# A change to a kernel

A Trainium2 kernel in Tile. Each change is traced through the code before it is run; then its result is given, and at the end why.

## The inputs

The reference program's inputs, by name, type and shape:

~~~text
x: float32 [8, 512, 256]
itok_B_0_7: int32 [8]
condB_tauraws: float32 [8]
cond_256: float32 [8, 64]
condB_bn2: float32 [8]
cond_1024: float32 [8, 256]
L0_cond_weight: float32 [8, 256, 256]
L0_cond_bias: float32 [8, 256]
L0_attn_Wq: float32 [256, 256]
L0_attn_Wk: float32 [256, 256]
L0_attn_Wv: float32 [256, 256]
L0_attn_Wo: float32 [256, 256]
L0_attn_G1: float32 [256, 16]
L0_attn_G2: float32 [16, 256]
L0_attn_gamma: float32 [256]
L0_attn_beta: float32 [256]
L0_attn_theta: float32 [16, 1, 16]
L0_cond2_tau_ctx: float32 []
L0_cond2_Wg: float32 [256, 512]
L0_cond2_bg: float32 [256]
L0_cond2_Wn1: float32 [64, 256]
L0_cond2_bn1: float32 [64]
L0_cond2_Wsoma: float32 [256, 256]
L0_cond2_bsoma: float32 [256]
L0_cond2_Wtemp: float32 [256, 256]
L0_cond2_btemp: float32 [256]
L0_cond2_Wout: float32 [256, 256]
L0_cond2_gamma: float32 [256]
L0_cond2_beta: float32 [256]
L0_ffn_w_gate: float32 [1024, 256]
L0_ffn_w_up: float32 [1024, 256]
L0_ffn_w_down: float32 [256, 1024]
~~~

## The kernel

This version passes the check below. Parts that the changes do not touch are left out, as marked.

~~~python
import heapq
import math
from contextlib import ExitStack
import concourse.bass as bass
import concourse.tile as tile
from concourse import mybir
from concourse.masks import make_identity
from concourse._compat import with_exitstack
F32 = mybir.dt.float32
BF = mybir.dt.bfloat16
I32 = mybir.dt.int32
AF = mybir.ActivationFunctionType
ALU = mybir.AluOpType
AX = mybir.AxisListType
P = 128
EPS = 1e-5
MAGIC = 12582912.0
CH = 32
TWO_PI_1 = 6.28125
TWO_PI_2 = 0.001934051513671875
TWO_PI_3 = 1.2556659146e-06
INV_TWO_PI = 0.15915494309189535
HALF_PI = 1.5707963267948966
PI_BELOW = 3.1415925
class Job:
    def __init__(self, engine, rank, made, cost, late):
        self.engine, self.rank, self.made, self.cost, self.late = engine, rank, made, cost, late
        self.waits, self.then, self.done, self.start = 0, [], False, None
class Plan:
    MATMULS = {"ptr": 0.069, "po": 0.028, "pg": 0.125, "pgt": 0.26, "pm": 0.26, "phq": 0.069, "pcq": 0.069}
    TABLES = {AF.Gelu: 1, AF.Silu: 2, AF.Exp: 3, AF.Ln: 4, AF.Sin: 2}
    HOP = 0.09
    def __init__(self):
        self.now = 0.0
        self.count = 0
        self.events = []
        self.rank = (0, 0)
        self.queue = []
        self.ready = {e: [] for e in ("vector", "scalar", "gpsimd", "sync")}
        self.busy = dict.fromkeys(("tensor", "vector", "scalar", "gpsimd", "sync"), False)
        self.order = {e: [] for e in self.busy}
        self.uses = {}
        self.pitch = {}
        self.before = {}
        self.table = 0
        self.port = {"vector": 0.0, "gpsimd": 0.0}
        self.tiling = None
        self.idle_from = self.warm = self.transfers = 0.0
    def span(self, ap):
        (row, rows), *rest = ap.ap
        pitch = self.pitch.get(ap.name, row)
        part, lo = divmod(ap.offset, pitch)
        return part, part + row // pitch * (rows - 1) + 1, lo, lo + sum(abs(step) * (n - 1) for step, n in rest) + 1
    def pending(self, ap, reads=False):
        p, q, lo, hi = self.span(ap)
        uses = self.uses[ap.name] = [u for u in self.uses.get(ap.name, ()) if not u[1].done]
        return [
            job for (a, b, c, d), job, write in uses if (write or reads) and a < q and p < b and c < hi and lo < d
        ]
    def left(self, tile):
        return all(u[1].done for u in self.uses.get(tile.name, ()))
    def follow(self, new, old):
        self.before[new.name] = [u[1] for u in self.uses.get(old.name, ()) if not u[1].done]
    def add(self, engine, op, args, kw, made):
        on_chip = lambda v: isinstance(v, bass.AP) and v.space != bass.MemoryType.DRAM
        outs = [v for v in (args[0] if args else kw["out"], kw.get("accum_out")) if isinstance(v, bass.AP)]
        ins = [v for v in [*args, *kw.values()] if on_chip(v) and not any(v is o for o in outs)]
        late = self.HOP
        if op == "dma_start":
            cost = 1.2 if "transpose" in kw else 0.45
            late = math.prod(outs[0].shape) * (4 if outs[0].dtype == F32 else 2) / (330e3 if ins else 240e3)
        else:
            cost = self.cost(engine, op, outs[0], ins, kw)
            if engine == "tensor":
                late = 0.2
        outs = [v for v in outs if on_chip(v)]
        psum = any(v.space == bass.MemoryType.PSUM for v in ins)
        job = Job(engine, (not psum, self.rank, self.count), made, cost, late)
        job.func = self.TABLES.get(args[2], 0) if op == "activation" else 0
        job.dma = op == "dma_start"
        wide = math.prod(outs[0].shape[1:]) > 1 if outs else False
        if engine == "vector":
            job.shared = wide and not psum and op in ("tensor_scalar", "tensor_copy", "memset")
        else:
            job.shared = wide and engine == "gpsimd" and op in ("tensor_tensor", "tensor_mul", "tensor_add", "tensor_copy")
        self.count += 1
        needs = {j for v in ins for j in self.pending(v)}
        for v in outs:
            needs.update(j for j in self.pending(v, reads=True) if not (job.dma and j.dma))
            needs.update(j for j in self.before.get(v.name, ()) if not j.done)
        if engine == "tensor":
            needs = {j for j in needs if j.engine != "tensor"}
        for v in ins:
            if v.space == bass.MemoryType.PSUM:
                needs.update(j for _, j, _ in self.uses.get(v.name, ()) if j.engine == engine and not j.done)
        for v in ins:
            self.uses.setdefault(v.name, []).append((self.span(v), job, False))
        for v in outs:
            self.uses.setdefault(v.name, []).append((self.span(v), job, True))
        job.waits = len(needs)
        for j in needs:
            j.then.append(job)
        if engine == "tensor":
            self.queue.append(job)
        elif not needs:
            heapq.heappush(self.ready[engine], (job.rank, job))
        self.begin(engine)
    def begin(self, engine):
        if self.busy[engine]:
            return
        if engine == "tensor":
            if not self.queue or self.queue[0].waits:
                return
            job = self.queue.pop(0)
            if self.now - self.idle_from > 2.0:
                self.warm = self.now + 3.5
            work = job.cost * (2.0 if self.now < self.warm else 1.0)
        else:
            if not self.ready[engine]:
                return
            job = heapq.heappop(self.ready[engine])[1]
            work = job.cost
            if engine == "scalar" and job.func and job.func != self.table:
                self.table = job.func
                work += 1.3
        if job.shared:
            other = {"vector": "gpsimd", "gpsimd": "vector"}[engine]
            work += max(self.port[other] - self.now, 0.0)
            self.port[engine] = self.now + work
        self.busy[engine] = True
        self.order[engine].append(job.made)
        end = self.now + work
        done = end + job.late
        if job.dma:
            self.transfers = max(self.transfers, self.now) + job.late
            done = max(self.transfers, self.now + 1.0) + 2.0
        job.start, job.end = self.now, end
        heapq.heappush(self.events, (end, 0, self.count, engine))
        self.count += 1
        heapq.heappush(self.events, (done, 1, self.count, job))
        self.count += 1
    def step(self):
        self.now, kind, _, what = heapq.heappop(self.events)
        if kind == 0:
            self.busy[what] = False
            if what == "tensor":
                self.idle_from = self.now
            self.begin(what)
            return
        what.done = True
        started = set()
        for job in what.then:
            job.waits -= 1
            if not job.waits:
                if job.engine != "tensor":
                    heapq.heappush(self.ready[job.engine], (job.rank, job))
                started.add(job.engine)
        for engine in started:
            self.begin(engine)
    def cost(self, engine, op, out, ins, kw):
        size = lambda ap: math.prod(ap.shape[1:])
        n = max(size(ap) for ap in [out] + ins)
        if engine == "tensor":
            rows, cols, n = ins[0].shape[0], size(ins[0]), size(out)
            rows, cols = ((32, 64, 128)[(v > 32) + (v > 64)] for v in (rows, cols))
            cycles = (2 if op == "transpose" else 4) if ins[0].dtype == F32 else 1
            work = max(n * cycles / 2400.0 * rows * cols / (P * P), 0.034)
            work = self.MATMULS.get(out.name.split("_")[0], work)
            change = 0.1 if (rows, cols) != self.tiling else 0.0
            self.tiling = rows, cols
            return work + change
        if engine == "vector":
            if op in ("tensor_scalar", "tensor_copy", "memset"):
                return 0.15 + 0.0006 * n
            return (0.1 + 0.00217 * n) if op == "tensor_tensor_scan" else 0.13 + 0.00108 * n
        if engine == "scalar":
            return 0.165 + 0.0009 * n + (0.2 if "accum_out" in kw else 0.0)
        if op in ("tensor_tensor", "memset", "iota", "tensor_mul", "tensor_add", "tensor_copy"):
            return 0.42 + 0.17 * n if n < 8 else 0.16 + 0.0023 * n
        return 0.2 + 0.05 * n if n < 8 else 0.3
    def keep(self, tc):
        info = mybir.DependencyInfo(mybir.DependencyClass.NoSync, mybir.DependencyReason.SCHED_ONLY)
        for engine in ("tensor", "vector", "scalar", "gpsimd"):
            for before, after in zip(self.order[engine], self.order[engine][1:]):
                tc.add_manual_dep(after.ins, before.ins.name, info, reason="order of issue")
class Engine:
    def __init__(self, plan, name, engine):
        self.plan, self.name, self.engine = plan, name, engine
    def __getattr__(self, op):
        issue = getattr(self.engine, op)
        def planned(*args, **kw):
            made = issue(*args, **kw)
            if op != "value_load":
                self.plan.add(self.name, op, args, kw, made)
            return made
        return planned
class Pool:
    def __init__(self, plan, pool, bufs):
        self.plan, self.pool, self.bufs, self.last = plan, pool, bufs, {}
    def tile(self, shape, dtype, tag=None, name=None):
        made = self.pool.tile(shape, dtype, tag=tag or name, name=name)
        self.plan.pitch[made.name] = math.prod(shape[1:])
        last = self.last.setdefault(tag or name, [])
        if len(last) == self.bufs:
            old = next((t for t in last if t.space == bass.MemoryType.PSUM and self.plan.left(t)), last[0])
            last.remove(old)
            self.plan.follow(made, old)
        last.append(made)
        return made
    def free(self, tag):
        last = self.last.get(tag, ())
        return self.bufs - len(last) + sum(self.plan.left(t) for t in last)
@with_exitstack
def adaln_attn_ffn_kernel(ctx: ExitStack, tc: tile.TileContext, a: dict, out: bass.AP):
    nc = tc.nc
    x = a["x"]
    B, T, C = x.shape
    NT = T // P
    KC = C // P
    NS = a["weightT"].shape[0]
    H, HD = 16, 16
    NG = 4
    D = a["blend"].shape[0]
    HN = a["wn1T"].shape[1]
    INNER = a["w_gateT"].shape[1]
    KI = INNER // P
    plan = Plan()
    engines = {n: Engine(plan, n, getattr(nc, n)) for n in ("tensor", "vector", "scalar", "gpsimd", "sync")}
    te, ve, ac, gp, sy = engines.values()
    def pool(name, bufs, **kw):
        return Pool(plan, ctx.enter_context(tc.tile_pool(name=name, bufs=bufs, **kw)), bufs)
    cp = pool("const", 1)
    ps = pool("ps", 4, space=bass.MemoryType.PSUM)
    ps_t = pool("ps_t", 1, space=bass.MemoryType.PSUM)
    p1, p2, p3, p4, p6 = (pool(f"p{n}", n) for n in (1, 2, 3, 4, 6))
    def bank(name, dtype=F32):
        return ps.tile([P, 512 if dtype == F32 else 1024], dtype, tag="ps", name=name)
    def four_banks(name):
        return ps_t.tile([P, 4, 512], F32, tag="ptr", name=name)
    def written(*aps):
        return not any(plan.pending(v) for v in aps)
    def needs(*aps, banks=1, four=False, when=lambda: True):
        return lambda: when() and written(*aps) and (ps_t.free("ptr") if four else ps.free("ps") >= banks)
    def paced(*aps):
        return lambda: written(*aps) and not plan.ready["vector"]
    ident = cp.tile([P, P], F32, name="ident")
    make_identity(nc, ident)
    ident_bf = cp.tile([P, P], BF, name="ident_bf")
    ve.tensor_copy(ident_bf, ident)
    ones = p1.tile([P, T // 2], F32, tag="h1", name="ones")[:, :P]
    ve.memset(ones, 1.0)
    minus_half = cp.tile([P, 1], F32, name="minus_half")
    ve.memset(minus_half, -0.5)
    first_silu = cp.tile([P, 1], F32, name="first_silu")
    ac.activation(first_silu, minus_half, AF.Silu)
    minus_magic = cp.tile([P, 1], F32, name="minus_magic")
    ve.memset(minus_magic, -MAGIC)
    causal = cp.tile([P, 64], F32, name="causal")
    for r in range(2):
        gp.affine_select(
            out=causal[64 * r : 64 * (r + 1), :],
            in_=ones[64 * r : 64 * (r + 1), :64],
            pattern=[[1, 64]],
            compare_op=ALU.is_ge,
            fill=0.0,
            base=0,
            channel_multiplier=-1,
        )
    own = cp.tile([P, 2, 2, HD], F32, name="own")
    ve.memset(own, 0.0)
    for j in range(4):
        ve.memset(own[32 * j : 32 * (j + 1), j // 2, j % 2, :], 1.0)
    sid_t = cp.tile([1, B], I32, name="sid_t")
    sy.dma_start(sid_t, a["sid"].rearrange("(o n) -> o n", o=1))
    def load_input(b):
        xs = p4.tile([P, NT, C], F32, tag="x", name=f"x_{b}")
        sy.dma_start(xs, x[b].rearrange("(t p) c -> p t c", p=P))
        sid = sy.value_load(sid_t[0:1, b : b + 1], min_val=0, max_val=NS - 1)
        wt = p1.tile([P, KC, C], F32, tag="wt", name=f"wt_{b}")
        sy.dma_start(
            wt,
            a["weightT"].rearrange("s (k p) o -> s p k o", p=P)[bass.ds(sid, 1)].rearrange("s p k o -> (s p) k o"),
        )
        bt = p2.tile([P, KC], F32, tag="bt", name=f"bt_{b}")
        sy.dma_start(bt, a["biasT"][bass.ds(sid, 1)].rearrange("s p k -> (s p) k"))
        return xs, wt, bt
    first_input = load_input(0)
    def load_w(name, src, eng=None):
        rows, cols = src.shape
        t = cp.tile([P, rows // P, cols], F32, name=name)
        (eng or sy).dma_start(t, src.rearrange("(k p) n -> p k n", p=P))
        return t
    def load_row(name, src):
        t = cp.tile([P, src.shape[0]], F32, name=name)
        sy.dma_start(t, src.partition_broadcast(P))
        return t
    theta_c = cp.tile([P, NG], F32, name="theta_c")
    ac.dma_start(theta_c, a["theta_c"])
    wkv = cp.tile([P, KC, 2, C], F32, name="wkv")
    for i, n in enumerate(("wk", "wv")):
        ac.dma_start(wkv[:, :, i, :], a[n].rearrange("(k p) n -> p k n", p=P))
    wq = load_w("wq", a["wq"], eng=ac)
    wo = load_w("wo", a["wo"])
    g1 = cp.tile([P, KC, 32], F32, name="g1")
    ve.memset(g1, 0.0)
    sy.dma_start(g1[:, :, :HD], a["g1"].rearrange("(k p) n -> p k n", p=P))
    g2 = cp.tile([64, C], F32, name="g2")
    ve.memset(g2, 0.0)
    for u in range(2):
        sy.dma_start(g2[32 * u : 32 * u + HD, :], a["g2"])
    gamma_a = load_row("gamma_a", a["gamma_a"])
    beta_a = load_row("beta_a", a["beta_a"])
    w = {}
    tau = p1.tile([P, D + 1], F32, tag="tau", name="tau")
    sy.dma_start(tau, a["taus"].partition_broadcast(P))
    blend = p1.tile([D, C], F32, tag="ends", name="blend")
    sy.dma_start(blend, a["blend"])
    raws = {}
    def load_raw(n, *places):
        rows, cols = a[n].shape
        half = rows // P // 2
        raws[n] = [
            place.tile([P, half * cols], F32, tag=tag, name=f"{n}_raw_{s}") for s, (place, tag) in enumerate(places)
        ]
        for s, raw in enumerate(raws[n]):
            sy.dma_start(
                raw.rearrange("p (k n) -> p k n", k=half), a[n].rearrange("(s k p) n -> s p k n", p=P, s=2)[s]
            )
# ... lines 329 to 332 left out
    w["wn2"] = cp.tile([P, D], F32, name="wn2")
    w["bn1"] = cp.tile([P, 1], F32, name="bn1")
# ... lines 335 to 338 left out
    for n in ("bsoma", "btemp"):
        w[n] = cp.tile([P, KC], F32, name=n)
# ... lines 341 to 347 left out
    def chunk(t):
        return slice(t * P, (t + 1) * P)
    diag = p1.tile([P, NG, P], F32, tag="tgate", name="diag")
    for g in range(NG):
        ve.tensor_scalar(diag[:, g, :], ident, theta_c[:, g : g + 1], None, ALU.mult)
    theta = bank("theta")
    te.matmul(theta, ones, diag.rearrange("p g n -> p (g n)"), start=True, stop=True)
    posn = p1.tile([P, NT], F32, tag="posn", name="posn")
    gp.iota(posn, pattern=[[P, NT]], base=0, channel_multiplier=1, allow_small_or_imprecise_dtypes=True)
    half_pi = cp.tile([P, 1], F32, name="half_pi")
    ve.memset(half_pi, HALF_PI)
    ang = p1.tile([P, NT, H * HD], F32, tag="og", name="ang")
    turns = p1.tile([P, NT, H * HD], F32, tag="x2T", name="turns")
    cs = cp.tile([P, NT, NG * P], F32, name="cs")
# ... lines 362 to 384 left out
    csT = cp.tile([P, NG, T], F32, name="csT")
    def turned_table():
        for g in range(NG):
            pt = bank(f"pcs_{g}")
            for t in range(NT):
                te.transpose(pt[:, t * P : (t + 1) * P], cs[:, t, g * P : (g + 1) * P], ident)
            ac.copy(csT[:, g, :], pt)
    vz_bufs = []
    for i in range(3):
        vz = cp.tile([P, 2, H // 2, 4, HD], F32, name=f"vz{i}")
        gp.memset(vz, 0.0)
        vz_bufs.append(vz)
    def layer_stats(src, mv_row):
        st = p3.tile([P, nc.vector.BN_STATS_DIM], F32, tag="bn", name="bn")
        ve.bn_stats(st, src)
        ve.bn_aggr(mv_row, st)
    def layer_rstd(mv, name):
        r = p2.tile([P, 2], F32, tag="rstd", name=name)
        gp.tensor_scalar(r, mv[:, :, 1], 4.0 * EPS, None, ALU.add)
        gp.tensor_tensor(r, r, minus_half.to_broadcast([P, 2]), ALU.pow)
        return r
    def attention(b, xs, wt, bt):
        x2s[b] = xs
        xT = p1.tile([P, KC, T], F32, tag="xT", name=f"xT_{b}")
        for k in range(KC):
            pt = bank(f"pxT_{b}_{k}")
            for t in range(NT):
                te.transpose(pt[:, chunk(t)], xs[:, t, chunk(k)], ident)
            ac.copy(xT[:, k, :], pt)
        yield needs(xT, wt, banks=2)
        yT = p1.tile([P, KC, T], F32, tag="yT", name=f"yT_{b}")
        for o in range(KC):
            py = bank(f"py_{b}_{o}")
            for k in range(KC):
                te.matmul(py, wt[:, k, chunk(o)], xT[:, k, :], start=k == 0, stop=k == KC - 1)
# ... lines 420 to 423 left out
        def project(t):
            tp, u = divmod(t, 2)
            pkv = bank(f"pkv_{b}_{t}")
            for k in range(KC):
                te.matmul(
                    pkv, yT[:, k, chunk(t)], wkv[:, k].rearrange("p e c -> p (e c)"), start=k == 0, stop=k == KC - 1
                )
            sg = p2.tile([P, H, HD], F32, tag="sg", name=f"sg_{b}_{t}")
            ac.activation(sg.rearrange("p h d -> p (h d)"), pkv[:, :C], AF.Silu)
            if u == 0:
                vzs[tp] = vz_bufs[(b * (NT // 2) + tp) % len(vz_bufs)]
                kTs[tp] = p2.tile([P, NG, 2 * P], F32, tag="kT", name=f"kT_{b}_{tp}")
            ac.copy(vzs[tp][:, u, :, 0:4:3, :], pkv[:, C:].rearrange("p (a e d) -> p a e d", e=2, d=HD))
            toks[t] = tok = p3.tile([P, NG * P], F32, tag="tok", name=f"ktok_{b}_{t}")
# ... lines 438 to 442 left out
        sqT = p1.tile([P, KC, T], F32, tag="xT", name=f"sqT_{b}")
        def queries(o):
            pq = bank(f"pq_{b}_{o}")
            for k in range(KC):
                te.matmul(pq, wq[:, k, chunk(o)], yT[:, k, :], start=k == 0, stop=k == KC - 1)
            ac.activation(sqT[:, o, :], pq, AF.Silu)
        def doubled(tp):
            half = slice(2 * P * tp, 2 * P * (tp + 1))
            qTs[tp] = qT = p2.tile([P, NG, 2 * P], F32, tag="qT", name=f"qT_{b}_{tp}")
            for e in range(2):
                for s in range(2):
                    sy.dma_start(qT[e::2, s::2, :], sqT[64 * s : 64 * (s + 1), :, half])
            gp.tensor_mul(qT, qT, csT[:, :, half])
        total = [None]
        sts = {}
        def turn(t):
            tp, u = divmod(t, 2)
            pt = bank(f"pkT_{b}_{t}")
            for g in range(NG):
                te.transpose(pt[:, chunk(g)], toks[t][:, chunk(g)], ident)
            ac.copy(kTs[tp][:, :, chunk(u)], pt.rearrange("p (g n) -> p g n", n=P))
        def states(t, tok):
            tp, u = divmod(t, 2)
            pst = [bank(f"pst_{b}_{t}_{r}")[:, :P].rearrange("p (g f) -> p g f", g=NG) for r in range(2)]
            for g in range(NG):
                for r, hh in ((0, 0), (1, 1), (0, 1), (1, 0)):
# ... lines 469 to 477 left out
            for r in range(2):
                c = 2 * t + r
                if c:
                    sts[c] = p6.tile([P, NG, 2, 2 * HD], F32, tag="st", name=f"st_{b}_{c}")
# ... lines 482 to 488 left out
                new = p3.tile([P, P], F32, tag="total", name=f"total_{b}_{c}")
# ... lines 490 to 496 left out
        def energies(tp, hh):
            kT, qT = kTs[tp], qTs[tp]
            pes = [bank(f"pe_{b}_{tp}_{2 * hh + e}").rearrange("p (g u n) -> p g u n", g=NG, u=2) for e in range(2)]
            for g in range(NG):
                for u in range(2):
# ... lines 502 to 507 left out
            for e in range(2):
                et = p4.tile([P, NG, 2, 64], F32, tag="et", name=f"et_{b}_{tp}_{2 * hh + e}")
# ... lines 510 to 515 left out
        def output(tp):
            qT, vz = qTs[tp], vzs[tp]
            po = [bank(f"po_{b}_{tp}_{r}")[:, :256].rearrange("p (h u n) -> p h u n", h=2, u=2) for r in range(2)]
            begun = set()
            def out(half, pair, u, r, *factors, last):
                q = 32 * pair
                te.matmul(po[r][q : q + 32, half, u, :], *factors, start=(r, q) not in begun, stop=last)
                begun.add((r, q))
# ... lines 524 to 532 left out
            for half in range(2):
                for u in range(2):
                    for e in range(2):
                        for turn in range(2):
                            for pair in range(4):
                                g, hh, r = 2 * half + pair // 2, pair % 2, (pair + turn) % 2
                                rows = slice(64 * r, 64 * (r + 1))
                                out(
# ... lines 541 to 545 left out
                                    ets[tp, hh, e][rows, g, u, :],
                                    last=half == 1 and u == 1 and e == 1,
                                )
            aTs[tp] = p2.tile([P, 2, 2 * P], F32, tag="aT", name=f"aT_{b}_{tp}")
            for r in range(2):
                ac.copy(aTs[tp].rearrange("p h (u r n) -> p h u r n", u=2, r=2)[:, :, :, r, :], po[r])
        def turned(t):
            yield needs(toks[t])
            turn(t)
            yield needs(toks[t], vzs[t // 2], banks=2)
            states(t, toks[t])
# ... lines 557 to 589 left out
        yield needs(yT)
        pg = bank(f"pg_{b}")[:64, : T // 2]
        for tp in range(NT // 2):
            for k in range(KC):
# ... lines 594 to 601 left out
        g1T = p1.tile([64, T // 2], F32, tag="g1T", name=f"g1T_{b}")
# ... lines 603 to 606 left out
        yield needs(g1T, banks=2)
        pgts = [bank(f"pgt_{b}_{r}").rearrange("p (u c) -> p u c", u=2) for r in range(2)]
        for tp in range(NT // 2):
            for u in range(2):
# ... lines 611 to 613 left out
        for r in range(2):
            gate = p2.tile([P, 2, C], F32, tag="gate", name=f"gate_{b}_{r}")
# ... lines 616 to 619 left out
        og = p1.tile([P, NT, C], F32, tag="og", name=f"og_{b}")
        for tp in range(NT // 2):
# ... lines 622 to 626 left out
            yield needs(aTs[tp])
            pw = bank(f"pw_{b}_{t}").rearrange("p (t c) -> p t c", t=2)
            for u in range(2):
                for k in range(KC):
# ... lines 631 to 633 left out
            mv = p2.tile([P, 2, 2], F32, tag="mv", name=f"mv_{b}_{t}")
# ... lines 635 to 648 left out
    def setup_cond2():
        ids = p1.tile([P, 1], I32, tag="ids", name="ids")
        gp.iota(ids, pattern=[[0, 1]], base=0, channel_multiplier=1)
        def of_ids(mask, scale, offset, name):
            part = p1.tile([P, 1], I32, tag="part", name=f"part_{name}")
            ve.tensor_scalar(part, ids, mask, None, ALU.bitwise_and)
            v = p1.tile([P, 1], F32, tag=name, name=name)
            ve.tensor_scalar(v, part, scale, offset, ALU.mult, ALU.add)
            return v
        place = of_ids(CH - 1, 1.0, 0.0, "place")
        left = of_ids(CH - 1, -1.0, float(CH - 1), "left")
        lag = p1.tile([P, CH], F32, tag="lag", name="lag")
        gp.iota(lag, pattern=[[1, CH]], base=0, channel_multiplier=0, allow_small_or_imprecise_dtypes=True)
        ve.tensor_scalar(lag, lag, place, None, ALU.subtract)
        within = p1.tile([P, CH], F32, tag="within", name="within")
# ... lines 664 to 671 left out
        own_trace = p1.tile([P, D], F32, tag="own_trace", name="own_trace")
        gp.iota(own_trace, pattern=[[1, D]], base=0, channel_multiplier=0, allow_small_or_imprecise_dtypes=True)
        ve.tensor_scalar(own_trace, own_trace, trace, None, ALU.is_equal)
        posn = p1.tile([P, T], F32, tag="tgate", name="posn")
# ... lines 676 to 683 left out
        behind = p1.tile([P, T], F32, tag="cq", name="behind")
# ... lines 685 to 687 left out
        w["tail"] = cp.tile([P, 4, D], F32, name="tail")
        gp.memset(w["tail"], 0.0)
        ptb = four_banks("pt_bw")[:, 0, :]
        for k in range(KC):
            te.transpose(ptb[:, k * D : (k + 1) * D], blend[:, chunk(k)], ident[:D, :D])
        w["bw_c"] = cp.tile([P, KC, D], F32, name="bw_c")
        bw = w["bw_c"]
        red = p1.tile([P, KC], F32, tag="red", name="red")
# ... lines 696 to 698 left out
        nsp = cp.tile([P, D + 1], F32, name="nsp")
# ... lines 700 to 705 left out
        nsp_r = p1.tile([P, 1], F32, tag="nsp_r", name="nsp_r")
        ve.tensor_reduce(nsp_r, own_trace, AX.X, ALU.add)
        tails = p1.tile([P, D], F32, tag="tails", name="tails")
# ... lines 709 to 711 left out
        w["alpha"] = cp.tile([P, 1], F32, name="alpha")
        ac.activation(w["alpha"], nsp[:, D : D + 1], AF.Exp)
        ac.activation(tails, tails, AF.Exp)
        w["reach"] = cp.tile([P, T], F32, name="reach")
        ac.activation(w["reach"], posn, AF.Exp, scale=nsp_r)
        w["decay"] = cp.tile([P, D, CH], F32, name="decay")
# ... lines 718 to 728 left out
        many = p1.tile([P, KC, P // D, D], F32, tag="ends", name="many")
        ve.tensor_copy(many, bw.unsqueeze(2).to_broadcast([P, KC, P // D, D]))
        w["bw_r"] = cp.tile([P, C], F32, name="bw_r")
        yield paced(many)
        ptb = four_banks("pt_bwr")[:, 0, :]
        for k in range(KC):
            te.transpose(ptb[:, chunk(k)], many[:, k].rearrange("p m d -> p (m d)"), ident)
        ve.tensor_copy(w["bw_r"], ptb[:, :C])
        yield paced(w["woutT"])
        means = p1.tile([P, KC], F32, tag="means", name="means")
# ... lines 739 to 742 left out
    def setup_ffn():
        w["wstep"] = cp.tile([P, 3], F32, name="wstep")
        for i, n in enumerate(("w_gateT", "w_upT", "w_downT")):
# ... lines 746 to 748 left out
            sums = p2.tile([P, 2], F32, tag="sums", name=f"sums_{i}")
# ... lines 750 to 753 left out
            for s in range(2):
                te.matmul(pt[:, :1], ones, sums[:, s : s + 1], start=s == 0, stop=s == 1)
            mean = w["wstep"][:, i : i + 1]
            ve.tensor_scalar(mean, pt[:, :1], 1.0 / (rows * cols), 1e-5, ALU.mult, ALU.max)
            inv = p2.tile([P, 1], F32, tag="winv", name=f"winv_{i}")
            ve.reciprocal(inv, mean)
            q = cp.tile([P, rows // P, cols], BF, name=n)
# ... lines 761 to 768 left out
    def cond2(b, part, parts):
        n = NT // parts
        tiles = range(part * n, (part + 1) * n)
        x2 = x2s[b]
        if part == 0:
            own2[b] = dict(
                xT=p1.tile([P, KC * T], F32, tag="x2T", name=f"x2T_{b}"),
                cT=p1.tile([P, KC * T], F32, tag="cT", name=f"cT_{b}"),
            )
        o2 = own2[b]
        def mine(name):
            return o2[name][:, part * KC * n * P : (part + 1) * KC * n * P].rearrange("p (k n) -> p k n", k=KC)
        def made(name, pool, shape, dtype=F32, tag=None):
            if part == 0:
                o2[name] = pool.tile(shape, dtype, tag=tag or name, name=f"{name}_{b}")
            return o2[name]
        def at(t):
            return chunk(t - tiles[0])
        xT, cT = mine("xT"), mine("cT")
        for k in range(KC):
            pt = bank(f"px2T_{b}_{part}_{k}")[:, : n * P]
            for t in tiles:
                te.transpose(pt[:, at(t)], x2[:, t, chunk(k)], ident)
            ac.copy(xT[:, k, :], pt)
            before = o2["cT"][:, (k + 1) * n * P - 1 : (k + 1) * n * P] if part else 0.0
# ... lines 794 to 797 left out
        yield needs(xT, when=lambda: modulated[b] == part)
        ph = bank(f"ph_{b}_{part}")[:, : n * P // 2]
        for k in range(KC):
            for s in range(2):
# ... lines 802 to 808 left out
        h1 = p1.tile([P, T // 2], F32, tag="h1", name=f"h1_{b}_{part}")[:, : n * P // 2]
        ac.activation(h1, ph, AF.Gelu, bias=w["bn1"])
# ... lines 811 to 813 left out
        for o in range(KC):
            pso = bank(f"pso_{b}_{part}_{o}")[:, : n * P]
            for k in range(KC):
                te.matmul(pso, w["wsomaT"][:, k, chunk(o)], xT[:, k, :], start=k == 0, stop=k == KC - 1)
# ... lines 818 to 820 left out
        pms = [
            bank(f"pm_{b}_{part}_{s}")[:, : n // 2 * D].rearrange("p (t d) -> p t d", d=D) for s in range(2)
        ]
        for t in range(n // 2):
# ... lines 825 to 851 left out
        for t in tiles[::2]:
            pwg = bank(f"pwg_{b}_{t}").rearrange("p (t c) -> p t c", t=2)
            for u in range(2):
                for k in range(2 * KC):
# ... lines 856 to 869 left out
        ends = made("ends", p1, [P, C])
        pc = bank(f"pc_{b}_{part}")[:, :C]
        for t in tiles:
            te.matmul(
# ... lines 874 to 880 left out
        ve.tensor_mul(ends[rows, :], pc[rows, :], w["bw_r"][rows, :])
        yield needs(ends, banks=2, when=lambda: ended[b] == part and done[b - 1, "cond2"])
        made("tempT", p1, [P, KC * T], tag="c2")
        tempT = mine("tempT")
        rows = slice(0, 32 * (tiles[-1] + 1))
        for k in range(KC):
            pr = bank(f"pr_{b}_{part}_{k}")[:, : n * P]
            te.matmul(
                pr.rearrange("p (r t n) -> p r t n", r=4, t=n),
# ... lines 890 to 896 left out
        for d, dm in zip(range(0, D, 4), dms):
            for k in range(KC):
# ... lines 899 to 920 left out
                terms = p1.tile([P, T], F32, tag="tgate", name=f"terms_{b}_{part}_{k}_{d}")
# ... lines 922 to 931 left out
        for o in range(KC):
            yield needs(tempT)
            pgt = bank(f"ptg_{b}_{part}_{o}")[:, : n * P]
            for k in range(KC):
                te.matmul(
# ... lines 937 to 942 left out
            gate = p1.tile([P, T], F32, tag="tgate", name=f"tgate_{b}_{part}_{o}")[:, : n * P]
# ... lines 944 to 953 left out
        for t in tiles[::m]:
            two = slice(t, t + m)
            if t > tiles[0]:
                yield needs(soma)
            pw = bank(f"pwo_{b}_{t}")[:, : m * C].rearrange("p (t c) -> p t c", t=m)
            squares = p2.tile([P, 2], F32, tag="squares", name=f"squares_{b}_{t}")[:, :m]
            for u in range(m):
                for k in range(KC):
                    te.matmul(
                        pw[:, u, :], soma[:, k, at(t + u)], w["woutT"][:, k, :], start=k == 0, stop=k == KC - 1
                    )
            for u in range(m):
                ac.activation(c2[:, t + u, :], pw[:, u, :], AF.Square, accum_out=squares[:, u : u + 1])
            ve.tensor_mul(c2[:, two, :], pw, w["gamma_c"].unsqueeze(1).to_broadcast([P, m, C]))
            rstd = p2.tile([P, 2], F32, tag="rstd_c", name=f"rstd_{b}_{t}")[:, :m]
            gp.tensor_scalar(rstd, squares, 1.0 / C, 4.0 * EPS, ALU.mult, ALU.add)
            gp.tensor_tensor(rstd, rstd, minus_half.to_broadcast([P, m]), ALU.pow)
            for u in range(m):
                ve.scalar_tensor_tensor(
                    c2[:, t + u, :], c2[:, t + u, :], rstd[:, u : u + 1], w["beta_c"], ALU.mult, ALU.add
                )
            ve.tensor_reduce(amax[:, two], c2[:, two, :], AX.X, ALU.max, apply_absolute_value=True)
            inv = act_scales(amax[:, two], [P, m], f"c_inv_{b}_{t}")
            ve.tensor_mul(
                steps[:, :, two],
                amax[:, two].unsqueeze(1).to_broadcast([P, 2, m]),
                w["wstep"][:, :2].unsqueeze(2).to_broadcast([P, 2, m]),
            )
            for u in range(m):
                ve.tensor_scalar(
                    c2[:, t + u, :], c2[:, t + u, :], inv[:, u : u + 1], MAGIC, ALU.mult, ALU.add
                )
            ac.activation(cq[:, two, :], c2[:, two, :], AF.Identity, bias=minus_magic)
        for t in tiles[::m]:
            two = slice(t, t + m)
            yield needs(cq[:, two])
            pt = bank(f"pcq_{b}_{t}", BF)[:, : m * C].rearrange("p (t k n) -> p t k n", t=m, k=KC)
            for u in range(m):
                for k in range(KC):
                    te.transpose(pt[:, u, k, :], cq[:, t + u, chunk(k)], ident_bf)
            ac.copy(cqT[:, two], pt)
            quantized[b] = t + m
    def act_scales(amax, shape, name):
        ve.tensor_scalar(amax, amax, 1e-5, 1.0 / 127.0, ALU.max, ALU.mult)
        inv = p2.tile(shape, F32, tag="inv" + name[0], name=name)
        ve.reciprocal(inv, amax)
        return inv
    def ffn(b):
        x2, (cqT, steps) = x2s[b], cqs[b]
        begun[b, "ffn"] = True
        hqs, turns = {}, {}
        last = b + 1 == B
        def product(t, first, size, *banks):
            for n, to in zip(("w_gateT", "w_upT"), banks):
                for j in range(0, size, 512):
                    for k in range(KC):
                        te.matmul(
                            to[:, j : j + 512],
                            cqT[:, t, k, :],
                            w[n][:, k, first + j : first + j + 512],
                            start=k == 0,
                            stop=k == KC - 1,
                        )
        def shaped(t, h, first, size, gate, up):
            part = h[:, first : first + size]
            ac.activation(part, gate, AF.Silu, scale=steps[:, 0, t : t + 1])
            ve.scalar_tensor_tensor(part, up, steps[:, 1, t : t + 1], part, ALU.mult, ALU.mult)
        def inner(t):
            h = p2.tile([P, INNER], F32, tag="kT" if last else "h", name=f"h_{b}_{t}")
            if b + 2 < B:
                yield needs(cqT[:, t], four=True, when=lambda: quantized[b] > t)
                pgu = four_banks(f"pgu_{b}_{t}").rearrange("p (n j) m -> p n (j m)", n=2)
                product(t, 0, INNER, pgu[:, 0], pgu[:, 1])
                shaped(t, h, 0, INNER, pgu[:, 0], pgu[:, 1])
            else:
                for j in range(0, INNER, 512):
                    yield needs(cqT[:, t], banks=2, when=lambda: quantized[b] > t)
                    pg, pu = bank(f"pgg_{b}_{t}_{j}"), bank(f"pup_{b}_{t}_{j}")
                    product(t, j, 512, pg, pu)
                    shaped(t, h, j, 512, pg, pu)
            hmax = p2.tile([P, 1], F32, tag="hmax", name=f"hmax_{b}_{t}")
            ve.tensor_reduce(hmax, h, AX.X, ALU.max, apply_absolute_value=True)
            hinv = act_scales(hmax, [P, 1], f"h_inv_{b}_{t}")
            hstep = (p3 if last else p2).tile([P, 6 if last else 1], F32, tag="bn" if last else "hstep", name=f"hstep_{b}_{t}")
            hstep = hstep[:, :1]
            ve.tensor_scalar(hstep, hmax, w["wstep"][:, 2:3], None, ALU.mult)
            ve.tensor_scalar(h, h, hinv, MAGIC, ALU.mult, ALU.add)
            hq = (p3 if last else p2).tile([P, INNER], BF, tag="tok" if last else "hq", name=f"hq_{b}_{t}")
            ac.activation(hq, h, AF.Identity, bias=minus_magic)
            hqs[t] = hq, hstep
        def turned(t):
            yield lambda: t in hqs and needs(hqs[t][0])()
            hq, hstep = hqs[t]
            pt = bank(f"phq_{b}_{t}", BF).rearrange("p (k n) -> p k n", k=KI)
            for k in range(KI):
                te.transpose(pt[:, k, :], hq[:, chunk(k)], ident_bf)
            hqT = p2.tile([P, KI, P], BF, tag="aT" if last else "hqT", name=f"hqT_{b}_{t}")
            ac.copy(hqT, pt)
            turns[t] = hqT, hstep
        def outer(t):
            yield needs(turns[t][0])
            hqT, hstep = turns.pop(t)
            pd = bank(f"pd_{b}_{t}")[:, :C]
            for k in range(KI):
                te.matmul(pd, hqT[:, k, :], w["w_downT"][:, k, :], start=k == 0, stop=k == KI - 1)
            res = p2.tile([P, C], F32, tag="res", name=f"res_{b}_{t}")
            ve.scalar_tensor_tensor(res, pd, hstep, x2[:, t, :], ALU.mult, ALU.add)
            sy.dma_start(out[b, chunk(t), :], res)
            finished[b] = t + 1
        def all_inner():
            for t in range(NT):
                yield lambda: finished[b] > t - 3
                yield from inner(t)
        def all_outer():
            yield from turned(0)
            for t in range(NT):
                if t + 1 < NT:
                    yield from turned(t + 1)
                yield from outer(t)
        def both():
            yield from inner(0)
            for t in range(NT):
                if t + 1 < NT:
                    yield from inner(t + 1)
                yield from turned(t)
                yield from outer(t)
        return [all_inner(), all_outer()] if last else [both()]
    x2s, cqs, own2 = {}, {}, {}
    passed, blended, normed = {-1: True}, {-1: True}, dict.fromkeys(range(B), 0)
    for b in range(B):
        passed[b] = blended[b] = False
    scanned, modulated, ended, quantized, finished = (dict.fromkeys(range(B), 0) for _ in range(5))
    loaded = {0: first_input}
    wt_free = [0]
    head, tail, begun, done = {}, {}, {}, {}
    for b in range(-1, B):
        head[b] = tail[b] = b < 0
        for what in ("attention", "cond2", "ffn"):
            begun[b, what] = done[b, what] = b < 0
    done[-2, "ffn"] = True
    done[0, "setup_cond2"] = done[0, "setup_ffn"] = False
    running = {}
    following = {"load": 1, "attention": 0, "cond2": 0, "ffn": 0}
    def start(rank, b, what, parts, ready):
        running[rank] = [ready, b, what, parts]
    def first(b, part, parts):
        x2 = x2s[b][:, part * NT // parts : (part + 1) * NT // parts]
        return needs(x2, banks=2, when=lambda: scanned[b] == part and normed[b] * parts > 2 * part)
    start((4, 0), 0, "setup_cond2", setup_cond2(), paced(blend, tau))
    start((4, 1), 0, "setup_ffn", setup_ffn(), paced())
    while True:
        b = following["load"]
        if b < B and wt_free[0] >= b and (b < 3 or done[max(b - 4, 0), "ffn"]):
            plan.rank = (3, b)
            loaded[b] = load_input(b)
            following["load"] += 1
        b = following["attention"]
        if b < B and b in loaded and head[b - 1]:
            start((3, b), b, "attention", attention(b, *loaded[b]), needs(loaded[b][0], banks=2))
            following["attention"] += 1
        b = following["cond2"]
        if b < B and normed[b] >= (2 if b + 1 < B else 1) and passed[b - 1] and done[0, "setup_cond2"] and done[0, "setup_ffn"]:
            parts = 1 if b + 1 < B else 2
            for part in range(parts):
                start((2, b, part), b, ("cond2", part), cond2(b, part, parts), first(b, part, parts))
            following["cond2"] += 1
        b = following["ffn"]
        if b < B and quantized[b] and (done[b - 1, "ffn"] or b + 1 == B):
            streams = ffn(b)
            for rank, stream in zip(((1 if b < B - 2 else 2.5, b),) if len(streams) == 1 else ((2.4, b), (2.3, b)), streams):
                start(rank, b, "ffn", stream, lambda: True)
            following["ffn"] += 1
        ripe = [] if plan.queue else [r for r in sorted(running) if running[r][0]()]
        if ripe:
            plan.rank = ripe[0]
            _, b, what, parts = running[ripe[0]]
            ready = next(parts, None)
            if ready is None:
                done[b, what] = True
                if what == ("cond2", 1 if b + 1 == B else 0):
                    done[b, "cond2"] = True
                del running[ripe[0]]
            else:
                running[ripe[0]][0] = ready
        elif plan.events:
            plan.step()
        else:
            assert not running
            break
    plan.keep(tc)
def kernel(**inputs):
    import numpy as np
    import concourse.bacc as bacc
    from concourse.bass_utils import run_bass_kernel_spmd
    i = {k: np.asarray(v) for k, v in inputs.items()}
    L = "L0_"
    blocks = lambda v: v.reshape(*v.shape[:-1], -1, P).swapaxes(-1, -2)
    theta = i[L + "attn_theta"].reshape(4, 4, 1, 16)
    theta = np.broadcast_to(theta, (4, 4, 2, 16)).reshape(4, P).T
    laid = {
        "x": i["x"],
        "sid": i["itok_B_0_7"],
        "weightT": i[L + "cond_weight"].transpose(0, 2, 1),
        "biasT": blocks(i[L + "cond_bias"]),
        "wq": i[L + "attn_Wq"],
        "wk": i[L + "attn_Wk"],
        "wv": i[L + "attn_Wv"],
        "wo": i[L + "attn_Wo"],
        "g1": i[L + "attn_G1"],
        "g2": i[L + "attn_G2"],
        "gamma_a": i[L + "attn_gamma"],
        "beta_a": i[L + "attn_beta"],
        "theta_c": theta,
        "taus": np.concatenate([i["condB_tauraws"], i[L + "cond2_tau_ctx"].reshape(1)]),
        "wgT": i[L + "cond2_Wg"].T,
        "bg": i[L + "cond2_bg"],
        "wn1T": i[L + "cond2_Wn1"].T,
        "bn1": i[L + "cond2_bn1"],
        "wn2T": i["cond_256"].T,
        "bn2": i["condB_bn2"],
        "blend": i["cond_1024"],
        "wsomaT": i[L + "cond2_Wsoma"].T,
        "bsoma": blocks(i[L + "cond2_bsoma"]),
        "wtempT": i[L + "cond2_Wtemp"].T,
        "btemp": blocks(i[L + "cond2_btemp"]),
        "woutT": i[L + "cond2_Wout"].T,
        "gamma_c": i[L + "cond2_gamma"],
        "beta_c": i[L + "cond2_beta"],
        "w_gateT": i[L + "ffn_w_gate"].T,
        "w_upT": i[L + "ffn_w_up"].T,
        "w_downT": i[L + "ffn_w_down"].T,
    }
    nc = bacc.Bacc("TRN2", target_bir_lowering=False, num_devices=1)
    arrays, aps = {}, {}
    for name, v in laid.items():
        v = np.ascontiguousarray(v)
        arrays[f"in_{name}_dram"] = v
        aps[name] = nc.dram_tensor(f"in_{name}_dram", v.shape, mybir.dt.from_np(v.dtype), kind="ExternalInput").ap()
    shape = i["x"].shape
    out = nc.dram_tensor("out_0_dram", shape, F32, kind="ExternalOutput").ap()
    with tile.TileContext(nc) as tc:
        adaln_attn_ffn_kernel(tc, aps, out)
    r = run_bass_kernel_spmd(nc, [arrays], core_ids=[0])
    return r.results[0]["out_0_dram"]
~~~

## The check

Each version is built for the chip and then run in the instruction-level simulator with its race detector on. The run must end, and the outputs must be finite and agree with the reference within bounds. A version can fail by a data race, a semaphore race, a deadlock, NaN or inf, wrong values, a read of memory that it has not written, or a refusal by the build. The simulator fills memory that was never written with NaN and refuses most reads of bytes that still belong to an earlier tile. Tile gives a tile its slot at its first write; tiles of one tag take their slots in the order in which the code first writes them, while other ready work may be reordered; a deadlock over slots is found when the kernel is built.

## Change 1, to the kernel above

~~~diff
--- before.py
+++ after.py
@@ -139,6 +139,8 @@
         self.count += 1
         heapq.heappush(self.events, (done, 1, self.count, job))
         self.count += 1
+    def idle(self, engine):
+        return 0.0 if self.busy[engine] or self.queue else self.now - self.idle_from
     def step(self):
         self.now, kind, _, what = heapq.heappop(self.events)
         if kind == 0:
@@ -1136,7 +1138,11 @@
             else:
                 running[ripe[0]][0] = ready
         elif plan.events:
-            plan.step()
+            if running and plan.idle("tensor") > 0.5 and ps.free("ps"):
+                plan.rank = (9, 0)
+                te.matmul(bank("unread")[:, :P], ones, ones, start=True, stop=True)
+            else:
+                plan.step()
         else:
             assert not running
             break
~~~

### Trace

1. The diff by hunk. Hunk 1 adds `Plan.idle`: 0.0 while the engine is busy or `self.queue` holds jobs, else `self.now - self.idle_from`; it touches no chip memory. Hunk 2 alters the `elif plan.events` branch: with generators in `running`, tensor idle above 0.5 and a free `ps` slot, it sets rank (9, 0) and issues a matmul. That writes [128, 128] F32 of a new bank tile "unread" (tag "ps", 4 slots) and reads `ones` twice; otherwise it steps as before.

2. Operands. `ones` is a [128, 128] F32 SBUF slice, legal as stationary and moving operand. The output is 128 fp32 columns, 512 bytes of a 2 KiB bank. `start=True` clears has_written bits over that bank only, and the bank is the tile's own. `Plan.cost` finds no "unread" in MATMULS and uses its formula. Nothing is illegal here.

3. Can the planning loop spin? A new matmul enters `queue`, and `begin` starts it or leaves it queued. Either way `idle` then returns 0.0, so `plan.step()` runs next. When the job ends, `idle_from` is reset, so the next filler needs another 0.5. At the end `running` is empty, so fillers stop. Planning terminates.

4. The bank. Could "unread" take a live slot? `ps.free("ps")` demands fewer than 4 tiles or one fully done, and `Pool.tile` records the old one through `follow`. The tile has one writer and no reader, so its slot is released after that matmul. No circular need arises from the bank itself.

5. Who owns the bytes of `ones`? `ones = p1.tile([P, T // 2], F32, tag="h1", name="ones")[:, :P]`, and `p1` has one buffer per tag. `ve.memset(ones, 1.0)` writes it. Its printed readers are `affine_select`, the theta matmul and the row-sum matmuls in setup_ffn. Then cond2 makes `h1 = p1.tile([P, T // 2], F32, tag="h1", ...)`, first written by `ac.activation(h1, ph, AF.Gelu, ...)`. cond2 starts only with `done[0, "setup_ffn"]`, so those printed reads precede h1_0_0. `h1` and `ones` share the sole slot.

6. Does a filler come after h1_0_0? Fillers during the opening loads are harmless. Take the last batch, t = 3. `phq` tiles hold 1024 BF columns as KI blocks of 128, so INNER is 1024. After the last gate/up product: Silu on 512 columns, about 0.63; the multiply, 0.68; `tensor_reduce` over 1024, 1.24; small vector operations; `tensor_scalar`, 0.76; the Identity activation, 1.09, plus hops. That is above 4.5, while the tensor engine has at most outer(1), turned(2) and outer(2) left. One outer is 8 × 256 / 2400, about 0.85, and one turned is 8 × 0.069, about 0.55. A gap above 0.5 is left, `running` holds both ffn streams, and events fall inside the gap. A bank is free once these tiles are consumed. So at least one filler reads `ones` after every h1 was written in plan order. Gaps earlier in cond2 would only add more.

7. Does the planner notice? `pending` is keyed by `ap.name`; it looks up `ones`, not `h1_...`. `follow` took the unfinished accessors of `ones` when h1_0_0 was created and knows nothing of later ones. So the filler is planned as ready at once.

8. What does Tile make of it? A tile's release depends on all its accessors, so `ones` now keeps its slot until the last filler. h1_0_0's first write, the Gelu activation, needs that release. Can the last filler run first? `plan.keep` chains each tensor instruction after its predecessor in `order["tensor"]`, and likewise on scalar.

9. Close the chain with printed lines. The late filler follows the last batch's outer(2) or earlier `pd` matmuls. Those read `hqT`, written by `ac.copy(hqT, pt)`. On scalar, `keep` puts that copy after the Gelu writing h1_0_0. The Gelu waits for the release of `ones`, which waits for the late filler. The circle is: Gelu, scalar order, `hqT` copy, `pd` matmul, tensor order, filler, release of `ones`, Gelu. The left-out lines of cond2 are not needed for it.

10. Could it instead surface as a stale read of h1's data through `ones`? That would need h1 to receive the slot before the late filler is issued; the release over all accessors forbids it. The read never gets that far.

11. Weighing. The bank use and operands hold up. The late read of `ones` makes a slot cycle on every schedule that keeps the chained orders, and the slot scheduler meets it while building. The forecast is a deadlock found at build, with the stale read of step 10 as the lesser alternative.

Verdict before the run: it deadlocks (chance of passing: 3 in 100).

### Result

The version deadlocked.

~~~text
DeadlockException: Deadlock detected!
Tile x_4_3007 (needed by I-3008, InstDMACopy from kernel.py::194) is waiting for a slot of tag 'x' of pool 'p4' (bufs=4); all of that tag's slots are held by x_0_105, x_1_252, x_2_1066, x_3_2335.
Tile wt_3_2346 (needed by I-2347, InstDMACopy from kernel.py::194) is waiting for a slot of tag 'wt' of pool 'p1' (bufs=1); all of that tag's slots are held by wt_2_1077.
Tile h1_0_0_1161 (needed by I-1162, InstActivation from kernel.py::194) is waiting for a slot of tag 'h1' of pool 'p1' (bufs=1); all of that tag's slots are held by ones_86.
If the tiles on a line above must be live at the same time, raise bufs= for their tag or give some of them another tag.
  line 1200, in kernel: with tile.TileContext(nc) as tc:
~~~

## Trying a fix

Steps 5 to 9 found it: late fillers keep ones_86 in the sole h1 slot, so h1_0_0_1161, written by activation I-1162, waits forever. The x_4 and wt_3 waits are likely downstream. Fillers need lasting operands; `ident` in `cp` supplies them without extra space.

~~~diff
--- before.py
+++ after.py
@@ -1141,5 +1141,5 @@
             if running and plan.idle("tensor") > 0.5 and ps.free("ps"):
                 plan.rank = (9, 0)
-                te.matmul(bank("unread")[:, :P], ones, ones, start=True, stop=True)
+                te.matmul(bank("unread")[:, :P], ident, ident, start=True, stop=True)
             else:
                 plan.step()
~~~

`ident` has its own slot in the one-buffer const pool and is written before any filler, so no later tile waits for its release, and `ones` is released as before the change. No SBUF is added. The fillers still take PSUM banks and shift the planned order, which could expose another slot cycle or an ordering fault in left-out lines; with each bank taken only when free, that looks less likely than a pass. Chance of passing: 79 in 100.

The patched version passed the check.

The run confirms that reading `ident` removes the "h1" cycle, and that no second fault that the check can see lay behind it. It does not test the patched version on a chip. The patch cures the fault for the check and gives up nothing of the change: the fillers, their bank and the `idle` test stay. The x and wt waits went with it, as the try expected. No other printed place needs mending.

## Why change 1 failed

The deciding rule is that a tile gives up its slot only after all its accessors, wherever the code issues them. It comes from Tile's behaviour, and the message agrees with it by naming the holder.

Before the change, the printed reads of `ones` ended with `setup_ffn`, and cond2 starts only when `done[0, "setup_ffn"]` holds, so the slot came free before the Gelu needed it. `ident` has its own tag in the `const` pool and no successor, so no tile waits for its release.

On a chip. The build stops while the instructions are being ordered, so no program exists and nothing reaches a chip.

The trace in hindsight. No change of verdict follows from the runs. Steps 5, 8 and 9 decided the case and hold.

Step 6 supports them less firmly. It is wrong that `running` holds both ffn streams in that gap: after its last `yield`, `inner(3)` issues the product and all the work behind it in one go, so `all_inner` ends and is deleted. `all_outer` stays, so the test of `running` still holds. The step's vector and scalar work, 0.63 + 0.68 + 1.24 + 0.76 + 1.09, is 4.40 before hops and small operations. Its tensor work is 2 × 0.85 + 0.55, or 2.25, and that is generous: `all_outer` runs `turned(3)` before outer(2), so outer(2) cannot fill the gap. This makes a filler after every h1 very likely but does not prove it, because the `ffn` stream of batch B - 2 may still have tensor work there, which the step does not count.

The result settles the alternative in step 10: the build stopped with the slot still held, so no stale read was reached. The patched version keeps the same filler, bank use and `idle` test, which agrees with steps 2 to 4 that these are sound.

To carry over. When a planner inserts filler instructions that reuse an existing tile as operand, check that tile's tag and `bufs`, and whether a later tile of that tag is first written before the last filler is issued. A name such as `ones` does not show that the tile is a lasting constant.
